# A change to a kernel

A Trainium2 kernel in raw Bass. Each change is traced through the code before it is run; then its result is given, and at the end why.

## The inputs

From the reference program:

~~~python
kernel_name = 'mk_gps_d2_gnn_r32_5e556d'
~~~

The reference program's inputs, by name, type and shape:

~~~text
x: float32 [3125, 256]
src: int32 [50000]
dst: int32 [50000]
edge_type_8: int32 [50000]
L0_gnn_W0: float32 [256, 512]
L0_gnn_b0: float32 [256]
L0_gnn_W1: float32 [256, 512]
L0_gnn_b1: float32 [256]
L0_mix_wq: float32 [256, 256]
L0_mix_bq: float32 [256]
L0_mix_wk: float32 [256, 256]
L0_mix_bk: float32 [256]
L0_mix_wv: float32 [256, 256]
L0_mix_bv: float32 [256]
L0_mix_wo: float32 [256, 256]
L0_mix_bo: float32 [256]
L0_ffn_Wr: float32 [256, 8]
L0_ffn_br: float32 [8]
L0_ffn_W1: float32 [8, 256, 256]
L0_ffn_b1: float32 [8, 256]
L0_ffn_g1: float32 [8, 256]
L0_ffn_be1: float32 [8, 256]
L0_ffn_m1: float32 [8, 256]
L0_ffn_v1: float32 [8, 256]
L0_ffn_W2: float32 [8, 256, 256]
L0_ffn_b2: float32 [8, 256]
L0_ffn_g2: float32 [8, 256]
L0_ffn_be2: float32 [8, 256]
L0_ffn_m2: float32 [8, 256]
L0_ffn_v2: float32 [8, 256]
L0_ffn_Wo: float32 [8, 256, 256]
L0_ffn_bo: float32 [8, 256]
L1_gnn_weight: float32 [8, 256, 256]
L1_gnn_bias: float32 [256]
L1_mix_w_qkv: float32 [256, 1536]
L1_mix_w_out: float32 [512, 256]
L1_mix_b_out: float32 [256]
L1_ffn_Wg: float32 [256, 8]
L1_ffn_bg: float32 [8]
L1_ffn_bias: float32 [8]
L1_ffn_W1: float32 [8, 256, 512]
L1_ffn_b1: float32 [8, 512]
L1_ffn_W2: float32 [8, 512, 256]
L1_ffn_b2: float32 [8, 256]
~~~

## The kernel

This version passes the check below. Parts that the changes do not touch are left out, as marked.

~~~python
from contextlib import ExitStack
import concourse.bass as bass
from concourse import mybir
P = 128
N = 3125
D = 256
E = 50000
NT = (N + P - 1) // P
LAST = N - (NT - 1) * P
GT = 4
NG = NT // GT
EP = 125
EC = E // EP
CH = 32
PART = 8
HOTS = 16
LOADS = 8
UNIT = CH // 2
NCH = (E + NT * (P - 1)) // P
TURNS = (NCH + CH - 1) // CH
SLOTS = TURNS * CH
ROW = D + 4
DS = D + 2
NE = 8
HW = 512
# ... lines 26 to 28 left out
COLS = 4
HCOLS = 2
# ... lines 31 to 36 stand in the diff
F16 = mybir.dt.float16
I32 = mybir.dt.int32
U32 = mybir.dt.uint32
# ... lines 40 to 42 left out
ds = bass.ds
class Steps:
    def __init__(self, eng, sem):
        self.eng, self.sem, self.base = eng, sem, 0
        self.t = self.per = self.k = 0
    def did(self, ins):
        ins.then_inc(self.sem, 1)
        self.k += 1
    def count(self):
        return self.t * self.per + (self.base + self.k)
    def wait(self):
        self.eng.wait_ge(self.sem, self.count())
    def link(self, ins):
        self.did(ins)
        self.wait()
    def turn(self, t, per):
        if not self.per:
            self.base, self.k = self.base + self.k, 0
        assert not self.per or self.k == self.per, (self.k, self.per)
        self.t, self.per, self.k = t, per, 0
    def ended(self, turns):
        assert self.k == self.per, (self.k, self.per)
        self.base, self.t, self.per, self.k = self.base + turns * self.per, 0, 0, 0
def tiles(eng):
    with eng.Fori(0, NT // 2) as i:
        for s in range(2):
            yield i * 2 + s, s
    yield NT - 1, 0
def groups(eng):
    with eng.Fori(0, NG) as g:
        yield g, GT
    yield NG, NT - NG * GT
def turns(eng):
# ... lines 76 to 81 stand in the diff
        work[s % UNIT](i * 2 + u, u)
def program(nc, T, out, stop=None):
    with ExitStack() as ctx:
        def sb(name, shape, dt=F32):
            return ctx.enter_context(nc.sbuf_tensor(name, shape, dt))
        def sem(name):
            return ctx.enter_context(nc.semaphore(name))
        def dram(name, shape):
            return nc.dram_tensor(name, shape, F32, kind="Internal").ap()
        bank = [ctx.enter_context(nc.psum_tensor(f"bank{i}", [P, 512], F32)) for i in range(8)]
# ... lines 92 to 97 stand in the diff
        STAT = sb("STAT", [P, NT * 6])
        MV = sb("MV", [P, 8, NT])
        IDX = [sb(f"IDX{i}", [P, SLOTS], I32) for i in range(2)]
        LOC = [sb(f"LOC{i}", [P, SLOTS]) for i in range(2)]
        TIL = [sb(f"TIL{i}", [P, SLOTS], I32) for i in range(2)]
        idxb = sb("idxb", [P, CH], I32)
        ident = sb("ident", [P, P])
        tri = sb("tri", [P, P])
        trin = sb("trin", [P, P])
        ones = sb("ones", [P, P])
        zeros = sb("zeros", [P, 512])
        iotai = sb("iotai", [P, SLOTS], I32)
# ... lines 110 to 116 stand in the diff
            n = 1
            for k in shape:
                n *= k
            v = arena[:, at:at + n]
            if len(shape) == 2:
                return v.rearrange("p (a b) -> p a b", b=shape[1])
            if len(shape) == 3:
                return v.rearrange("p (a b c) -> p a b c", b=shape[1], c=shape[2])
            return v
# ... lines 126 to 136 left out
        DT = view(AGG, 4096, (4, P))
        MP = view(AGG, 4608, (4, D))
        WEFF = view(AGG, 5632, (2, D))
# ... lines 140 to 156 stand in the diff
        tmpf = [AGG[:, 3600 + 400 * i:4000 + 400 * i] for i in range(6)]
        moves = [AGG[:, 4400:6000], WA[:, 10368:11968]]
# ... lines 159 to 163 left out
        cnt = small[:, 0:NT]
# ... lines 165 to 167 left out
        xin = [RA[:, 256 * s:256 * s + 256] for s in range(2)]
        xT = [view(RA, 512 + 256 * s, (2, P)) for s in range(2)]
# ... lines 170 to 184 left out
        xg = view(RA, 0, (2, GT * P))
        xgin = view(RA, 1024, (GT, D))
        h1 = [view(RA, 2048 + 1024 * s, (2, GT * P)) for s in range(2)]
# ... lines 188 to 196 stand in the diff
        pool_step, dve_step, act_step = sem("pool_step"), sem("dve_step"), sem("act_step")
        phase = sem("phase")
# ... lines 199 to 210 stand in the diff
        perm_ready, perm_used, perm_done = sem("perm_ready"), sem("perm_used"), sem("perm_done")
        idx_ready, hot_ready = sem("idx_ready"), sem("hot_ready")
        gathered = [sem(f"gathered{s}") for s in range(CH)]
        summed = sem("summed")
        added = sem("added")
        class Barrier:
            def __init__(self, eng):
                self.eng, self.n = eng, 0
            def __call__(self):
                self.n += 1
                self.eng.drain().then_inc(phase, 1)
                self.eng.wait_ge(phase, 5 * self.n)
        S = {n: sem(n) for n in (
            "c1_m c2_r c2_d c1_in c1_T c1_xT c1_p c1_v c1_kb c1_e c1_kf c1_kv kv_done "
# ... lines 225 to 240 stand in the diff
        def wait_alone(eng, signal, value):
            if not isinstance(value, int):
                value = eng.to_reg(value)
                eng.wait_ge(consts, 6)
            eng.wait_ge(signal, value)
        block = ctx.enter_context(nc.Block())
        @block.sync
        def _(sp):
# ... lines 249 to 257 left out
            for i, n in enumerate(("L0_mix_bk", "L0_mix_bv", "L0_mix_bo", "L0_gnn_b0", "L0_gnn_b1", "L1_gnn_bias", "L1_mix_b_out")):
                sp.dma_start(bias[:, i, :], T[n].partition_broadcast(P)).then_inc(w_in, 16)
            sp.dma_start(bq[:, :], T["bq"]).then_inc(w_in, 16)
# ... lines 261 to 278 stand in the diff
            sp.dma_start(table1.rearrange("(t p) d -> p t d", p=P),
                         XN[:, :].rearrange("p (t d) -> p t d", d=ROW)[:, :, 0:D]).then_inc(stored, 16)
            sp.wait_ge(stored, 32)
            barrier()
# ... lines 283 to 294 stand in the diff
                rows = LAST if isinstance(t, int) else P
                sp.wait_ge(S["g_ha"], t * 2 + 2 + 1)
                sp.wait_ge(S["g_hd"], t * 2 + 2 + 1)
# ... lines 298 to 301 left out
                sp.dma_start(src, ho[s][0:rows, :].rearrange("p (r d) -> p r d", r=NE)).then_inc(hall_stored[s], 16)
            sp.wait_ge(hall_stored[0], 16 * 14)
            sp.wait_ge(hall_stored[1], 16 * 13)
# ... lines 305 to 319 stand in the diff
            pool.memset(X[:, (NT - 1) * D:(NT + 1) * D], 0.0).then_inc(x_pad, 1)
# ... lines 321 to 329 stand in the diff
                               pattern=[[1, P]], channel_multiplier=-1).then_inc(consts, 1)
            pool.affine_select(out=trin[:, :], in_=ones[:, :], compare_op=ALU.is_ge, fill=0.0, base=0,
                               pattern=[[1, P]], channel_multiplier=-1).then_inc(consts, 1)
            for _ in range(2):
                barrier()
            def gather(layer, table, cols):
                with pool.Fori(0, TURNS) as i:
                    for q in range(CH // PART):
                        wait_alone(pool, idx_ready, (i + TURNS * layer) * (CH // PART) + (q + 1))
                        for s in range(q * PART, (q + 1) * PART):
                            pool.indirect_dma_start(out=ring[:, s, 0:cols], out_offset=None, in_=table,
                                                    in_offset=bass.IndirectOffsetOnAxis(ap=idxb[:, s:s + 1], axis=0)
# ... lines 342 to 345 left out
            barrier()
            gather(1, table1[:, :], D)
# ... lines 348 to 355 stand in the diff
            st = Steps(dve, dve_step)
            for name, k in CREDIT["dve"].items():
                dve.sem_inc(S[name], k)
            dve.sem_inc(added, PSB)
            def stats(n):
# ... lines 361 to 375 left out
                st.did(dve.scalar_tensor_tensor(MV[:, 4, :], MV[:, 0, :], -1.0, MV[:, 1, :], ALU.mult, ALU.mult))
            def norm(dst, t):
# ... lines 378 to 384 stand in the diff
                st.turn(t, 1)
# ... lines 386 to 391 stand in the diff
                m = [moves[n][0:EP, EC * k:EC * (k + 1)] for k in range(4)]
# ... lines 393 to 429 stand in the diff
                st.link(dve.tensor_scalar(g[4], g[2], 7, None, ALU.logical_shift_right))
                st.did(dve.tensor_copy(m[0], g[3]))
# ... lines 432 to 464 left out
            with dve.Fori(0, EC // COLS) as i:
                for s in range(COLS):
# ... lines 467 to 473 stand in the diff
                dve.wait_ge(std_ready, 2 + k)
                st.link(dve.reciprocal(sc[:, 2 * k, :], sc[:, 2 * k + 1, :]))
# ... lines 476 to 529 left out
                dve.tensor_tensor(vb[s][:, 0:D], p[:, D:2 * D], bias[:, 1, :], ALU.add).then_inc(S["c1_v"], 1)
# ... lines 531 to 534 left out
                dve.scalar_tensor_tensor(kf[s], kb[s], 0.0, mb[s], ALU.max, ALU.add).then_inc(S["c1_kf"], 1)
# ... lines 536 to 545 left out
                dve.scalar_tensor_tensor(kf[s], eb[s], 1.0, kb[s], ALU.min, ALU.add).then_inc(S["c2_qf"], 1)
# ... lines 547 to 559 left out
                dve.tensor_tensor(xt(t), xt(t), bank[4][:, D:2 * D], ALU.add).then_inc(S["c2_x"], 1)
# ... lines 561 to 563 left out
                dve.tensor_tensor(xt(t), xt(t), bank[3][:, 0:D], ALU.add).then_inc(S["i_x"], 1)
# ... lines 565 to 571 left out
                    dve.tensor_scalar(nb[s], AGG[:, ds(t * DS, D)], MV[:, 3, ds(t, 1)], None, ALU.mult).then_inc(S["d_nb"], 1)
# ... lines 573 to 581 left out
                        dve.tensor_scalar(XN[:, ds(t * ROW, D)], mb[s], 0.0, None, ALU.max).then_inc(S["d_u"], 1)
                    else:
                        dve.scalar_tensor_tensor(xt(t), mb[s], 0.0, xt(t), ALU.max, ALU.add).then_inc(S["d_u"], 1)
# ... lines 585 to 607 left out
            def x_add(g, n_tiles, e, scale, psum_banks, sig_y, sig_acc, sig_b):
                dve.wait_ge(S[sig_y], g * NE + (e + READY))
                if e == 0:
                    dve.wait_ge(S[sig_b], g + 2)
                else:
                    dve.wait_ge(S[sig_acc], g * NE + (e + 1))
                for j in range(n_tiles):
                    x_ = xt(g * GT + j)
                    ins = dve.scalar_tensor_tensor(x_, bank[psum_banks + j // 2][:, (j % 2) * D:(j % 2 + 1) * D],
                                                   scale[:, j * NE + e:j * NE + e + 1], x_, ALU.mult, ALU.add)
                ins.then_inc(S[sig_acc], 1)
# ... lines 619 to 663 left out
                dve.tensor_scalar(rs[:, 16:32], rs[:, 0:16], 1.0 / HEAD1, LN_EPS, ALU.mult, ALU.add).then_inc(S["g_var"], 1)
# ... lines 665 to 668 left out
                    dve.tensor_copy(ho[s][:, q * 512:(q + 1) * 512], bank[2 + q][:, :]).then_inc(S["g_hd"], 1)
# ... lines 670 to 679 left out
            dve.tensor_scalar(DT[64:P, :, 64:P], b1[64:P, :, 64:P], 1.0 / N, None, ALU.mult).then_inc(S["g_dtr"], 1)
            dve.wait_ge(S["g_mp"], 1)
            for h in range(2):
# ... lines 683 to 741 stand in the diff
            for name, k in CREDIT["act"].items():
                act.sem_inc(S[name], k)
# ... lines 744 to 848 left out
            for t, s in tiles(act):
# ... lines 850 to 864 left out
                act.activation(rs[:, 48:64], rs[:, 16:32], ACT.Sqrt).then_inc(S["g_std"], 1)
            barrier()
# ... lines 867 to 888 stand in the diff
            barrier = Barrier(pe)
            for name, k in CREDIT["pe"].items():
# ... lines 891 to 897 left out
            def column(c, b, A, R):
                pe.wait_ge(perm_ready, c + 1)
# ... lines 900 to 917 stand in the diff
                    with pe.Fori(0, EC // COLS) as i:
# ... lines 919 to 922 left out
            def transpose(dst, src):
                for k in range(src.shape[-1] // P):
                    mm = pe.transpose(dst[:, k * P:(k + 1) * P], src[:, k * P:(k + 1) * P], ident[:, :])
                return mm
# ... lines 927 to 1046 left out
                def first(e):
                    for m in range(2):
                        pe.wait_ge(S["f_h1"], g * 16 + (2 * e + m + FREE))
                        for k in range(2):
                            mm = pe.matmul(bank[2 + m][:, 0:W], w1[:, e, k, m * P:(m + 1) * P], xg[:, k, 0:W],
                                           start=(k == 0), stop=(k == 1))
                        mm.then_inc(S["f_l1"], 1)
                def second(e):
                    pe.wait_ge(S["f_h1"], g * 16 + (2 * e + 1 + READY))
                    for m in range(2):
                        pe.wait_ge(S["f_h2"], g * 16 + (2 * e + m + FREE))
                        for k in range(2):
                            mm = pe.matmul(bank[m][:, 0:W], w2[:, e, k, m * P:(m + 1) * P], h1[e % 2][:, k, 0:W],
                                           start=(k == 0), stop=(k == 1))
                        mm.then_inc(S["f_l2"], 1)
# ... lines 1062 to 1133 left out
                                   start=(p == 0), stop=(p == 3))
            mm.then_inc(S["g_we"], 1)
            barrier()
# ... lines 1137 to 1186 stand in the diff
    import concourse.bacc as _bacc
    from concourse import mybir as _mybir
    from concourse.bass_utils import run_bass_kernel_spmd as _run
# ... lines 1190 to 1202 stand in the diff
    for name, v in laid.items():
        v = _np.ascontiguousarray(v)
        arrays[f"in_{name}"] = v
        T[name] = nc.dram_tensor(f"in_{name}", v.shape, _mybir.dt.from_np(v.dtype), kind="ExternalInput").ap()
# ... lines 1207 to 1210 left out
~~~

## The check

Each version is built for the chip and then run in the instruction-level simulator with its race detector on. The run must end, and the outputs must be finite and agree with the reference within bounds. A version can fail by a data race, a semaphore race, a deadlock, NaN or inf, wrong values, a read of memory that it has not written, or a refusal by the build. The simulator fills memory that was never written with NaN and refuses most reads of bytes that still belong to an earlier tile. The race detector takes semaphore waits and drains, with what follows from them, as order. Queue order serves between TensorE's matmuls and transposes, except in the row-tile case below; on another engine it does not order a compute instruction's write after an earlier compute instruction's read, whatever the distance. It also counts as data races, when nothing orders them, two engines on one PSUM bank and 32-partition quadrant, reads included; two matmuls from different row tiles of one tiling mode into one bank and quadrant; and two Pool instructions in which different Q7 cores both read or both write the same 16 partitions, the cores being counted from each operand's start partition. A wait on an engine's compute instruction covers its earlier compute instructions. Most reads of SBUF or PSUM bytes last written under another tensor's name are refused, padding included.

## Change 1, to the kernel above

~~~diff
--- before.py
+++ after.py
@@ -31,6 +31,15 @@
 CPT = 16
 C0 = TURNS * CPT
 assert TURNS == NT // 2 + 1 and EC - C0 == (TURNS - 1) * CPT
+TOP = 2
+ITEMS = TOP * NT
+XCH = (TOP * N + NE * (P - 1)) // P
+assert XCH % 2 == 0
+DUMP = XCH * P
+XSLOTS = XCH + 2
+WST = 1024
+BST = HW + D
+OG = 5
 LN_EPS = 1e-5
 BN_EPS = 1e-3
 F32 = mybir.dt.float32
@@ -76,6 +85,12 @@
     with eng.Fori(0, TURNS - 1) as i:
         yield i, 2
     yield TURNS - 1, 1
+def chunks(eng):
+    yield 0, 0, 0, 0, 0
+    with eng.Fori(0, XCH // 2 - 1) as i:
+        yield i * 2 + 1, 1, i, i, i + 1
+        yield i * 2 + 2, 0, i, i + 1, i + 1
+    yield XCH - 1, 1, XCH // 2 - 1, XCH // 2 - 1, XCH // 2
 def beside(work, i, tiles_here, s):
     u = s // UNIT
     if u < tiles_here and s % UNIT in work:
@@ -92,6 +107,8 @@
         table0 = dram("table0", (NT * P, ROW))
         table1 = dram("table1", (NT * P, D))
         hall = dram("hall", (NE * N, D))
+        xs = dram("xs", (XSLOTS * P, D))
+        ys = dram("ys", (XCH * P, D))
         X = sb("X", [P, (NT + 1) * D])
         XN = sb("XN", [P, NT * ROW])
         AGG = sb("AGG", [P, (NT + 1) * DS])
@@ -110,7 +127,7 @@
         iota = sb("iota", [P, SLOTS])
         iota16 = sb("iota16", [P, SLOTS], F16)
         bias = sb("bias", [P, 9, D])
-        small = sb("small", [P, 256])
+        small = sb("small", [P, 384])
         WA = sb("WA", [P, 16384])
         RA = sb("RA", [P, 7296])
         def view(arena, at, shape):
@@ -140,17 +157,16 @@
         v1 = view(WA, 0, (NE, 2, HW))
         v2 = view(WA, 8192, (NE, 4, D))
         bo_e = sb("bo_e", [NE, D])
-        b2_e = sb("b2_e", [NE, D])
         wr0 = sb("wr0", [P, 2, NE])
         wg1 = sb("wg1", [P, 2, NE])
         gate_b = sb("gate_b", [P, 3, NE])
         bn = sb("bn", [P, 10, 2 * NE])
         sc = sb("sc", [P, 4, 2 * NE])
-        hb = sb("hb", [P, NE * 4])
+        beyond = sb("beyond", [P, 1])
+        rowi = sb("rowi", [P, 1], I32)
         bq = sb("bq", [P, 2])
         kvbd = sb("kvbd", [P, 2, D + NE])
         oh = view(WA, 0, (NT, EC))
-        zrow = AGG[:, 0:400]
         pos = AGG[:, 400:800]
         scan = [AGG[:, 800:1200], AGG[:, 1200:1600]]
         tmpi = [AGG[:, 1600 + 400 * i:2000 + 400 * i].bitcast(I32) for i in range(5)]
@@ -188,9 +204,20 @@
         h2 = [view(RA, 4096 + 1024 * s, (2, GT * P)) for s in range(2)]
         rt = view(RA, 6144, (8, GT * NE))
         wT = RA[0:NE, 6400:6400 + GT * P]
-        hw = [view(RA, 2048 + 2048 * s, (4, GT * P)) for s in range(2)]
-        rt1 = view(RA, 6144, (10, GT * NE))
-        wT1 = RA[0:NE, 6500:6500 + GT * P]
+        hs = [RA[:, 1024 + 512 * s:1536 + 512 * s] for s in range(2)]
+        hT = [view(RA, 2048 + 512 * s, (4, P)) for s in range(2)]
+        yo = [RA[:, 3072 + 256 * s:3328 + 256 * s] for s in range(2)]
+        logits, best = view(RA, 3600, (NT, NE)), view(RA, 3800, (NT, NE))
+        bestat = RA[:, 4000:4200].bitcast(U32).rearrange("p (t e) -> p t e", e=NE)
+        chosen = view(RA, 4200, (TOP, NT))
+        mask = view(RA, 4300, (NE, ITEMS))
+        rank = [RA[:, 4700 + 50 * s:4700 + 50 * s + ITEMS] for s in range(2)]
+        ipos = RA[:, 4800:4800 + ITEMS]
+        item_to = IDX[0][:, 0:ITEMS]
+        item_from = IDX[0][:, 64:64 + ITEMS]
+        wexp, bexp = TIL[0], TIL[1]
+        eb1 = view(AGG, 0, (NE, BST))
+        yr = [view(XN, 0, (NT, ROW)), view(RA, 0, (NT, D))]
         def xt(t):
             return X[:, ds(t * D, D)]
         consts = sem("consts")
@@ -199,12 +226,13 @@
         x_in = sem("x_in")
         edges_in = sem("edges_in")
         w_in = sem("w_in")
-        w2_in = sem("w2_in")
-        w3_in = sem("w3_in")
         stored = sem("stored")
         hall_stored = [sem(f"hall_stored{s}") for s in range(2)]
         out_stored = sem("out_stored")
         x_pad = sem("x_pad")
+        xs_zeroed, scattered = sem("xs_zeroed"), sem("scattered")
+        xs_in = [sem(f"xs_in{s}") for s in range(2)]
+        ys_stored = [sem(f"ys_stored{s}") for s in range(2)]
         var_ready, std_ready = sem("var_ready"), sem("std_ready")
         counts_ready, prefix_ready = sem("counts_ready"), sem("prefix_ready")
         nch_ready, chend_ready, ge_ready, til_ready = (sem(n) for n in ("nch_ready", "chend_ready", "ge_ready", "til_ready"))
@@ -225,16 +253,15 @@
             "c2_in c2_T c2_xT c2_q c2_qb c2_e c2_qf c2_n c2_o c2_oT c2_oTs c2_y c2_x "
             "d_in d_nb d_T d_cT d_y d_u "
             "f_in f_T f_xT f_r f_rm f_re f_w f_wT f_wTs f_b f_bx f_l1 f_h1 f_l2 f_h2 f_y f_acc "
-            "wkv_c g_in g_c g_T g_xT g_kvp g_h g_ha g_hd g_sq g_var g_std g_kc g_vc g_dt g_dtr g_mp g_mps g_we g_wes "
-            "i_in i_T i_xT i_y i_x "
-            "j_in j_T j_xT j_r j_d j_e j_oh j_w j_wT j_wTs j_b j_bx j_l1 j_h1 j_y j_acc").split()}
+            "wkv_c g_in g_c g_T g_xT g_kvp g_h g_ha g_hd g_sq g_var g_std g_kc g_vc g_dt g_dtr g_mp g_mps g_we "
+            "i_in i_T i_xT i_y i_x r_in r_d r_e items_ready e_T e_xT e_l1 e_h e_Th e_hT e_l2 e_y x_done").split()}
         CREDIT = {
             "act": {"c1_in": 2, "c1_xT": 2, "c1_e": 2, "c2_in": 2, "c2_xT": 2, "c2_oTs": 2, "d_in": 2, "d_cT": 2,
-                    "f_h1": 2, "f_h2": 2, "g_vc": 1, "g_ha": 1, "j_xT": 1, "g_xT": 2, "i_xT": 2, "j_h1": 2},
+                    "f_h1": 2, "f_h2": 2, "g_vc": 1, "g_ha": 1, "g_xT": 2, "i_in": 2, "i_xT": 2, "e_xT": 2, "e_hT": 2},
             "pe": {"c1_T": 2, "c1_p": 2, "c1_kv": 2, "c2_T": 2, "c2_q": 2, "c2_n": 2, "c2_oT": 2, "c2_y": 2,
-                   "d_T": 2, "d_y": 2, "f_l2": 3, "f_T": 1, "g_dt": 1, "g_h": 5, "j_T": 1, "f_l1": 1, "j_l1": 1, "f_y": 2, "g_T": 2, "i_T": 2, "i_y": 2, "j_y": 2},
-            "dve": {"c1_v": 2, "c1_kf": 2, "c2_qf": 2, "c2_o": 2, "c2_x": 2, "d_nb": 2, "d_u": 2, "g_in": 2, "i_in": 2,
-                    "g_var": 1, "f_bx": 1, "f_acc": 1, "g_kc": 1, "g_hd": 1, "j_bx": 1, "j_acc": 1,
+                   "d_T": 2, "d_y": 2, "f_l2": 3, "f_T": 1, "g_dt": 1, "g_h": 5, "f_l1": 1, "f_y": 2, "g_T": 2, "i_T": 2, "i_y": 2, "e_T": 2, "e_l1": 2, "e_Th": 2, "e_l2": 2},
+            "dve": {"c1_v": 2, "c1_kf": 2, "c2_qf": 2, "c2_o": 2, "c2_x": 2, "d_nb": 2, "d_u": 2, "g_in": 2,
+                    "g_var": 1, "f_bx": 1, "f_acc": 1, "g_kc": 1, "g_hd": 1, "e_h": 2, "e_y": 2,
                     "i_x": 2},
         }
         FREE, READY = 1, 3
@@ -261,18 +288,20 @@
             for i, n in enumerate(("L0_ffn_br", "L1_ffn_bg", "L1_ffn_bias")):
                 sp.dma_start(gate_b[:, i, :], T[n].partition_broadcast(P)).then_inc(w_in, 16)
             sp.dma_start(bn[:, :, :], T["bn"]).then_inc(w_in, 16)
-            sp.dma_start(hb[:, :], T["hb"]).then_inc(w_in, 16)
             sp.dma_start(bo_e[:, :], T["L0_ffn_bo"]).then_inc(w_in, 16)
-            sp.dma_start(b2_e[:, :], T["L1_ffn_b2"]).then_inc(w_in, 16)
             sp.dma_start(wr0[:, :, :], T["L0_ffn_Wr"].rearrange("(k p) n -> p k n", p=P)).then_inc(w_in, 16)
             sp.dma_start(wg1[:, :, :], T["L1_ffn_Wg"].rearrange("(k p) n -> p k n", p=P)).then_inc(w_in, 16)
             for dst, n in ((gw[0], "W0T"), (gw[1], "W1T"), (wkv0[:, :, 0:D], "L0_mix_wk"), (wkv0[:, :, D:2 * D], "L0_mix_wv"),
                            (wq0, "L0_mix_wq"), (wo0, "L0_mix_wo")):
                 sp.dma_start(dst, T[n].rearrange("(k p) n -> p k n", p=P)).then_inc(w_in, 16)
+            sp.wait_ge(consts, 1)
+            sp.dma_start(xs.rearrange("(c p) d -> p c d", p=P), zeros[:, 0:D].unsqueeze(1).to_broadcast([P, XSLOTS, D])
+                         ).then_inc(xs_zeroed, 16)
             barrier()
             sp.dma_start(table0.rearrange("(t p) d -> p t d", p=P),
                          XN[:, :].rearrange("p (t d) -> p t d", d=ROW)).then_inc(stored, 16)
             sp.wait_ge(stored, 16)
+            sp.wait_ge(xs_zeroed, 16)
             barrier()
             barrier()
             barrier()
@@ -283,12 +312,12 @@
             barrier()
             for e in range(NE):
                 for dst, n in ((w1, "L0_ffn_W1"), (w2, "L0_ffn_W2"), (wo, "L0_ffn_Wo")):
-                    sp.dma_start(dst[:, e, :, :], T[n][e].rearrange("(k p) n -> p k n", p=P)).then_inc(w2_in, 16)
-            sp.wait_ge(w2_in, 16 * 3 * NE)
+                    sp.dma_start(dst[:, e, :, :], T[n][e].rearrange("(k p) n -> p k n", p=P)).then_inc(w_in, 16)
+            sp.wait_ge(w_in, 16 * (21 + 3 * NE))
             barrier()
             for dst, n in ((wr, "WrT"), (wkv1, "wkv"), (wqT1, "wqT"), (wout1, "L1_mix_w_out")):
-                sp.dma_start(dst, T[n].rearrange("(k p) n -> p k n", p=P)).then_inc(w3_in, 16)
-            sp.wait_ge(w3_in, 64)
+                sp.dma_start(dst, T[n].rearrange("(k p) n -> p k n", p=P)).then_inc(w_in, 16)
+            sp.wait_ge(w_in, 16 * (25 + 3 * NE))
             barrier()
             hall_v = hall.rearrange("(r n) d -> n r d", n=N)
             for t, s in tiles(sp):
@@ -305,15 +334,35 @@
             barrier()
             barrier()
             for e in range(NE):
-                sp.dma_start(v1[:, e, :, :], T["L1_ffn_W1"][e].rearrange("(k p) n -> p k n", p=P)).then_inc(w3_in, 16)
-                sp.dma_start(v2[:, e, :, :], T["L1_ffn_W2"][e].rearrange("(k p) n -> p k n", p=P)).then_inc(w3_in, 16)
-            sp.wait_ge(w3_in, 64 + 16 * 2 * NE)
-            barrier()
-            barrier()
-            sp.dma_start(out[0:(NT - 1) * P, :].rearrange("(t p) d -> p t d", p=P),
-                         X[:, 0:(NT - 1) * D].rearrange("p (t d) -> p t d", d=D)).then_inc(out_stored, 16)
+                sp.dma_start(v1[:, e, :, :], T["L1_ffn_W1"][e].rearrange("(k p) n -> p k n", p=P)).then_inc(w_in, 16)
+                sp.dma_start(v2[:, e, :, :], T["L1_ffn_W2"][e].rearrange("(k p) n -> p k n", p=P)).then_inc(w_in, 16)
+                sp.dma_start(eb1[:, e, 0:HW], T["L1_ffn_b1"][e].partition_broadcast(P)).then_inc(w_in, 16)
+                sp.dma_start(eb1[:, e, HW:BST], T["L1_ffn_b2"][e].partition_broadcast(P)).then_inc(w_in, 16)
+            sp.wait_ge(w_in, 16 * (25 + 7 * NE))
+            barrier()
+            for s in range(2):
+                sp.sem_inc(ys_stored[s], 16)
+                sp.dma_start(xin[s], xs[s * P:(s + 1) * P, :]).then_inc(xs_in[s], 16)
+            for c, s, before, now, after in chunks(sp):
+                if not (isinstance(c, int) and c == XCH - 1):
+                    sp.wait_ge(S["e_T"], c + READY)
+                    sp.dma_start(xin[s], xs[ds(c * P + 2 * P, P), :]).then_inc(xs_in[s], 16)
+                if not (isinstance(c, int) and c == 0):
+                    sp.wait_ge(S["e_y"], c + (READY - 1))
+                    sp.dma_start(ys[ds(c * P - P, P), :], yo[1 - s]).then_inc(ys_stored[1 - s], 16)
+            sp.wait_ge(S["e_y"], XCH - 1 + READY)
+            sp.dma_start(ys[(XCH - 1) * P:XCH * P, :], yo[1]).then_inc(ys_stored[1], 16)
+            for s in range(2):
+                sp.wait_ge(xs_in[s], 16 * (XCH // 2 + 1 - s))
+                sp.wait_ge(ys_stored[s], 16 * (XCH // 2 + 1))
+            barrier()
+            for g in range(NT // OG):
+                sp.wait_ge(S["x_done"], g + 1)
+                a, b = g * OG, min((g + 1) * OG, NT - 1)
+                sp.dma_start(out[a * P:b * P, :].rearrange("(t p) d -> p t d", p=P),
+                             X[:, a * D:b * D].rearrange("p (t d) -> p t d", d=D)).then_inc(out_stored, 16)
             sp.dma_start(out[(NT - 1) * P:N, :], X[0:LAST, (NT - 1) * D:NT * D]).then_inc(out_stored, 16)
-            sp.wait_ge(out_stored, 32)
+            sp.wait_ge(out_stored, 16 * (NT // OG + 1))
         @block.gpsimd
         def _(pool):
             barrier = Barrier(pool)
@@ -321,9 +370,10 @@
             pool.memset(ident[:, :], 0.0).then_inc(pool_step, 1)
             pool.memset(ones[:, :], 1.0).then_inc(pool_step, 1)
             pool.memset(zeros[:, :], 0.0).then_inc(consts, 1)
+            pool.iota(rowi[:, :], pattern=[[0, 1]], base=0, channel_multiplier=1).then_inc(pool_step, 1)
             pool.memset(XN[:, :], 1.0).then_inc(consts, 1)
             pool.iota(iotai[:, :], pattern=[[1, SLOTS]], base=0, channel_multiplier=0).then_inc(consts, 1)
-            pool.wait_ge(pool_step, 2)
+            pool.wait_ge(pool_step, 3)
             pool.affine_select(out=ident[:, :], in_=ident[:, :], compare_op=ALU.not_equal, fill=1.0, base=0,
                                pattern=[[-1, P]], channel_multiplier=1).then_inc(consts, 1)
             pool.affine_select(out=tri[:, :], in_=ones[:, :], compare_op=ALU.is_gt, fill=0.0, base=0,
@@ -348,8 +398,21 @@
             for _ in range(4):
                 barrier()
             gather(2, hall[:, :], D)
-            for _ in range(3):
-                barrier()
+            barrier()
+            pool.wait_ge(S["items_ready"], 1)
+            for k in range(TOP):
+                for t in range(NT):
+                    pool.indirect_dma_start(out=xs, out_offset=bass.IndirectOffsetOnAxis(ap=item_to[:, k * NT + t:k * NT + t + 1], axis=0),
+                                            in_=XN[:, t * ROW:t * ROW + D], in_offset=None).then_inc(scattered, 16)
+            pool.wait_ge(scattered, 16 * ITEMS)
+            barrier()
+            barrier()
+            for g in range(NT // OG):
+                for t in range(g * OG, (g + 1) * OG):
+                    for k in range(TOP):
+                        pool.indirect_dma_start(out=yr[k][:, t, 0:D], out_offset=None, in_=ys,
+                                                in_offset=bass.IndirectOffsetOnAxis(ap=item_from[:, k * NT + t:k * NT + t + 1], axis=0)
+                                                ).then_inc(gathered[g], 16)
         @block.vector
         def _(dve):
             barrier = Barrier(dve)
@@ -378,7 +441,9 @@
                 return dve.tensor_scalar(dst, xt(t), MV[:, 0, ds(t, 1)], MV[:, 1, ds(t, 1)], ALU.subtract, ALU.mult)
             dve.wait_ge(consts, 6)
             st.did(dve.tensor_copy(iota[:, :], iotai[:, :]))
-            st.link(dve.tensor_copy(iota16[:, :], iotai[:, :]))
+            st.did(dve.tensor_copy(iota16[:, :], iotai[:, :]))
+            dve.wait_ge(pool_step, 3)
+            st.link(dve.tensor_scalar(beyond[:, :], rowi[:, :], float(LAST), 16.0, ALU.is_ge, ALU.mult))
             dve.wait_ge(x_in, 32)
             stats(1)
             with dve.Fori(0, NT) as t:
@@ -386,6 +451,29 @@
                 st.did(norm(XN[:, ds(t * ROW, D)], t))
             st.ended(NT)
             barrier()
+            def starts(n, bins, slots):
+                c = [small[:, 32 * k:32 * k + bins] for k in range(1, 6)]
+                ci = [small[:, 256 + 32 * k:256 + 32 * k + bins].bitcast(I32) for k in range(2)]
+                r, ri = small[0:bins, 224:226], small[0:bins, 320:322].bitcast(I32)
+                st.wait()
+                dve.drain().then_inc(counts_ready, 1)
+                dve.wait_ge(prefix_ready, n + 1)
+                st.link(dve.tensor_scalar(ci[0], bank[0][:, 32:32 + bins], float(P - 1), None, ALU.add))
+                st.link(dve.tensor_scalar(ci[1], ci[0], 7, None, ALU.logical_shift_right))
+                st.link(dve.tensor_copy(c[0], ci[1]))
+                st.link(dve.tensor_tensor_scan(c[1], c[0], zeros[:, 0:bins], 0.0, ALU.add, ALU.add))
+                st.link(dve.tensor_tensor(c[2], c[1], c[0], ALU.subtract))
+                st.link(dve.scalar_tensor_tensor(c[3], c[2], float(P), bank[0][:, 0:bins], ALU.mult, ALU.add))
+                st.link(dve.tensor_scalar(c[4], c[3], -1.0, None, ALU.add))
+                st.link(dve.tensor_scalar(ri[:, 0:1], bank[0][0:bins, 64:65], float(P - 1), None, ALU.add))
+                st.link(dve.tensor_scalar(ri[:, 1:2], ri[:, 0:1], 7, None, ALU.logical_shift_right))
+                dve.tensor_copy(r[:, 0:1], ri[:, 1:2]).then_inc(nch_ready, 1)
+                dve.wait_ge(chend_ready, n + 1)
+                st.link(dve.tensor_copy(r[:, 1:2], bank[0][0:bins, 66:67]))
+                dve.tensor_scalar(RA[0:bins, 3000:3000 + slots], iota[0:bins, 0:slots], r[:, 1:2], None,
+                                  ALU.is_ge).then_inc(ge_ready, 1)
+                dve.wait_ge(til_ready, n + 1)
+                return c[4]
             def place(n):
                 key, other = edges[n][0:EP, :], edges[1 - n][0:EP, :]
                 f = [a[0:EP, :] for a in tmpf]
@@ -393,37 +481,17 @@
                 g = [a[0:EP, :] for a in tmpi]
                 st.did(dve.tensor_scalar(g[0], key, 7, None, ALU.logical_shift_right))
                 st.did(dve.tensor_scalar(g[1], key, P - 1, None, ALU.bitwise_and))
-                st.link(dve.memset(zrow, 0.0))
                 st.did(dve.tensor_copy(f[0], g[0]))
                 st.link(dve.tensor_copy(f[1], g[1]))
                 for b in range(NT):
                     st.did(dve.tensor_scalar(oh[0:EP, b, :], f[0], float(b), 0.0, ALU.is_equal, ALU.add,
                                              accum_out=cnt[0:EP, b:b + 1]))
-                st.wait()
-                dve.drain().then_inc(counts_ready, 1)
-                dve.wait_ge(prefix_ready, n + 1)
-                ti = tmpi[2][:, 0:NT]
-                c = [small[:, 32 * k:32 * k + NT] for k in range(1, 6)]
-                st.link(dve.tensor_scalar(ti, bank[0][:, 32:32 + NT], float(P - 1), None, ALU.add))
-                st.link(dve.tensor_scalar(tmpi[3][:, 0:NT], ti, 7, None, ALU.logical_shift_right))
-                st.link(dve.tensor_copy(c[0], tmpi[3][:, 0:NT]))
-                st.link(dve.tensor_tensor_scan(c[1], c[0], zrow[:, 0:NT], 0.0, ALU.add, ALU.add))
-                st.link(dve.tensor_tensor(c[2], c[1], c[0], ALU.subtract))
-                st.link(dve.scalar_tensor_tensor(c[3], c[2], float(P), bank[0][:, 0:NT], ALU.mult, ALU.add))
-                st.link(dve.tensor_scalar(c[4], c[3], -1.0, None, ALU.add))
-                st.link(dve.tensor_scalar(tmpi[2][0:NT, 40:41], bank[0][0:NT, 64:65], float(P - 1), None, ALU.add))
-                st.link(dve.tensor_scalar(tmpi[3][0:NT, 40:41], tmpi[2][0:NT, 40:41], 7, None, ALU.logical_shift_right))
-                dve.tensor_copy(small[0:NT, 224:225], tmpi[3][0:NT, 40:41]).then_inc(nch_ready, 1)
-                dve.wait_ge(chend_ready, n + 1)
-                st.link(dve.tensor_copy(small[0:NT, 225:226], bank[0][0:NT, 66:67]))
-                dve.tensor_scalar(RA[0:NT, 3000:3000 + SLOTS], iota[0:NT, :], small[0:NT, 225:226], None,
-                                  ALU.is_ge).then_inc(ge_ready, 1)
-                dve.wait_ge(til_ready, n + 1)
+                c = starts(n, NT, SLOTS)
                 st.did(dve.tensor_scalar(TIL[n][:, :], bank[1][:, 0:SLOTS], float((DS, D)[n]), None, ALU.mult))
                 st.link(dve.memset(pos, 0.0))
                 for b in range(NT):
-                    st.link(dve.tensor_tensor_scan(scan[b % 2][0:EP, :], oh[0:EP, b, :], zrow[0:EP, :],
-                                                   c[4][0:EP, b:b + 1], ALU.add, ALU.add))
+                    st.link(dve.tensor_tensor_scan(scan[b % 2][0:EP, :], oh[0:EP, b, :], zeros[0:EP, 0:EC],
+                                                   c[0:EP, b:b + 1], ALU.add, ALU.add))
                     st.link(dve.copy_predicated(pos[0:EP, :], oh[0:EP, b, :].bitcast(I32), scan[b % 2][0:EP, :]))
                 st.link(dve.tensor_copy(g[2], pos[0:EP, :]))
                 st.did(dve.tensor_scalar(g[3], g[2], P - 1, None, ALU.bitwise_and))
@@ -467,7 +535,7 @@
                     column(0, i * COLS + s, i * COLS + (s + 1), permA[s], permR[s])
             moved(0, bank[2], bank[3])
             place(1)
-            dve.wait_ge(w_in, 16 * 23)
+            dve.wait_ge(w_in, 16 * 21)
             for k in range(2):
                 b, g, be, m, v = (bn[:, 5 * k + j, :] for j in range(5))
                 dve.tensor_scalar(sc[:, 2 * k, :], v, BN_EPS, None, ALU.add).then_inc(var_ready, 1)
@@ -683,59 +751,72 @@
                 ins = dve.tensor_copy(MP[:, 2 * h:2 * h + 2, :].rearrange("p a b -> p (a b)"), bank[2 + h][:, :])
             ins.then_inc(S["g_mps"], 1)
             dve.wait_ge(S["g_we"], 1)
-            dve.tensor_copy(WEFF.rearrange("p a b -> p (a b)"), bank[4][:, :]).then_inc(S["g_wes"], 1)
+            dve.tensor_copy(WEFF.rearrange("p a b -> p (a b)"), bank[4][:, :])
             barrier()
             aggregate(2, X, D, D, [0, 1, 4, 5], {6: x_plus}, (6, S["i_x"]))
             dve.wait_ge(added, 3 * SLOTS + PSB)
             stats(6)
             barrier()
-            barrier()
-            for g, T_ in groups(dve):
-                st.turn(g, 7)
-                dve.wait_ge(S["j_T"], g + 1)
-                for j in range(T_):
-                    ins = norm(xgin[:, j, :], g * GT + j)
-                ins.then_inc(S["j_in"], 1)
-                dve.wait_ge(S["j_r"], g + 1)
-                n = T_ * NE
-                r = [rt1[:, k, :] for k in range(10)]
-                v = [a[:, 0:n].rearrange("p (t e) -> p t e", e=NE) for a in r]
-                st.did(dve.tensor_tensor(v[0], bank[6][:, 0:n].rearrange("p (t e) -> p t e", e=NE),
-                                         gate_b[:, 1:2, :].to_broadcast([P, T_, NE]), ALU.add))
-                wait_alone(dve, st.sem, st.count())
-                for j in range(T_):
-                    ins = dve.max(r[1][:, j * NE:(j + 1) * NE], r[0][:, j * NE:(j + 1) * NE])
-                st.did(ins)
-                wait_alone(dve, st.sem, st.count())
-                for j in range(T_):
-                    ins = dve.max_index(r[2][:, j * NE:(j + 1) * NE].bitcast(U32), r[1][:, j * NE:(j + 1) * NE],
-                                        r[0][:, j * NE:(j + 1) * NE])
-                st.link(ins)
-                st.did(dve.tensor_copy(r[3][:, 0:n], r[2][:, 0:n].bitcast(U32)))
-                dve.tensor_tensor(r[4][:, 0:T_], v[1][:, :, 1], v[1][:, :, 0], ALU.subtract).then_inc(S["j_d"], 1)
-                dve.wait_ge(S["j_e"], g + 1)
-                st.link(dve.tensor_scalar(r[6][:, 0:T_], r[5][:, 0:T_], 1.0, None, ALU.add))
-                st.link(dve.reciprocal(r[7][:, 0:T_], r[6][:, 0:T_]))
-                st.link(dve.tensor_tensor(r[7][:, GT:GT + T_], r[7][:, 0:T_], r[5][:, 0:T_], ALU.mult))
-                for j in range(T_):
-                    dve.tensor_scalar(r[8][:, j * NE:(j + 1) * NE], iota[:, 0:NE], r[3][:, j * NE:j * NE + 1], r[7][:, j:j + 1],
-                                      ALU.is_equal, ALU.mult)
-                    ins = dve.tensor_scalar(r[9][:, j * NE:(j + 1) * NE], iota[:, 0:NE], r[3][:, j * NE + 1:j * NE + 2],
-                                            r[7][:, GT + j:GT + j + 1], ALU.is_equal, ALU.mult)
-                ins.then_inc(S["j_oh"], 1)
-                dve.wait_ge(S["j_oh"], g + 1)
-                dve.tensor_tensor(r[8][:, 0:n], r[8][:, 0:n], r[9][:, 0:n], ALU.add).then_inc(S["j_w"], 1)
-                dve.wait_ge(S["j_wT"], g + 1)
-                dve.tensor_copy(wT1[:, 0:T_ * P], bank[7][0:NE, 0:T_ * P]).then_inc(S["j_wTs"], 1)
-                dve.wait_ge(S["j_b"], g + 1)
-                for j in range(T_):
-                    x_ = xt(g * GT + j)
-                    ins = dve.tensor_tensor(x_, x_, bank[6 + j // 2][:, (j % 2) * D:(j % 2 + 1) * D], ALU.add)
-                ins.then_inc(S["j_bx"], 1)
-                for e in range(NE):
-                    x_add(g, T_, e, rt1[:, 8, :], 4, "j_y", "j_acc", "j_bx")
-            st.ended(NG + 1)
-            barrier()
+            with dve.Fori(0, NT) as t:
+                norm(XN[:, ds(t * ROW, D)], t).then_inc(S["r_in"], 1)
+            dve.wait_ge(S["i_y"], 2 * NT + 2)
+            st.link(dve.tensor_tensor(logits, bank[2][:, 0:NT * NE].rearrange("p (t e) -> p t e", e=NE),
+                                      gate_b[:, 1:2, :].to_broadcast([P, NT, NE]), ALU.add))
+            for t in range(NT):
+                st.did(dve.max(best[:, t, :], logits[:, t, :]))
+            st.wait()
+            for t in range(NT):
+                st.did(dve.max_index(bestat[:, t, :], best[:, t, :], logits[:, t, :]))
+            dve.tensor_tensor(MV[:, 4, :], best[:, :, 1], best[:, :, 0], ALU.subtract).then_inc(S["r_d"], 1)
+            st.wait()
+            for k in range(TOP):
+                st.did(dve.tensor_copy(chosen[:, k, :], bestat[:, :, k]))
+            st.wait()
+            st.link(dve.tensor_tensor(chosen[:, :, NT - 1], chosen[:, :, NT - 1], beyond[:, :].to_broadcast([P, TOP]), ALU.add))
+            dve.wait_ge(S["r_e"], 1)
+            st.link(dve.tensor_scalar(MV[:, 6, :], MV[:, 5, :], 1.0, None, ALU.add))
+            st.link(dve.reciprocal(MV[:, 2, :], MV[:, 6, :]))
+            st.did(dve.tensor_tensor(MV[:, 3, :], MV[:, 2, :], MV[:, 5, :], ALU.mult))
+            items = chosen.rearrange("p k t -> p (k t)")
+            for e in range(NE):
+                st.did(dve.tensor_scalar(mask[:, e, :], items, float(e), 0.0, ALU.is_equal, ALU.add, accum_out=small[:, e:e + 1]))
+            c = starts(2, NE, XSLOTS)
+            st.did(dve.tensor_scalar(wexp[:, 0:XSLOTS], bank[1][:, 0:XSLOTS], float(NE - 1), float(WST), ALU.min, ALU.mult))
+            st.did(dve.tensor_scalar(bexp[:, 0:XSLOTS], bank[1][:, 0:XSLOTS], float(NE - 1), float(BST), ALU.min, ALU.mult))
+            st.link(dve.memset(ipos, float(DUMP)))
+            for e in range(NE):
+                st.link(dve.tensor_tensor_scan(rank[e % 2], mask[:, e, :], zeros[:, 0:ITEMS], c[:, e:e + 1], ALU.add, ALU.add))
+                st.link(dve.copy_predicated(ipos, mask[:, e, :].bitcast(I32), rank[e % 2]))
+            dve.tensor_copy(item_to, ipos).then_inc(S["items_ready"], 1)
+            st.did(dve.tensor_scalar(item_from, ipos, float(DUMP - 1), None, ALU.min))
+            barrier()
+            def out_bias(d, s, before, start):
+                dve.wait_ge(S["e_l2"], d + READY)
+                dve.wait_ge(ys_stored[s], before * 16 + 16)
+                dve.tensor_tensor(yo[s], bank[6 + s][:, 0:D], AGG[:, ds(start + HW, D)], ALU.add).then_inc(S["e_y"], 1)
+            for c, s, before, now, after in chunks(dve):
+                at, span = (0, 1) if isinstance(c, int) and c == 0 else (c - 1, 2)
+                _, b = nc.values_load_multi_w_load_instructions(
+                    bexp[0:1, ds(at, span)], engines=[mybir.EngineType.DVE], min_val=0, max_val=(NE - 1) * BST,
+                    skip_runtime_bounds_check_because="a minimum with the last expert's start bounds it")
+                dve.wait_ge(S["e_l1"], c + READY)
+                dve.wait_ge(S["e_Th"], c + FREE)
+                dve.tensor_tensor(hs[s], bank[2 + s][:, :], AGG[:, ds(b[-1], HW)], ALU.add).then_inc(S["e_h"], 1)
+                if not (isinstance(c, int) and c == 0):
+                    out_bias(c - 1, 1 - s, before, b[0])
+            out_bias(XCH - 1, 1, XCH // 2 - 1, b[-1])
+            barrier()
+            for g in range(NT // OG):
+                dve.wait_ge(gathered[g], 16 * (3 * TURNS + TOP * OG))
+                for k in range(TOP):
+                    for t in range(g * OG, (g + 1) * OG):
+                        x_ = xt(t)
+                        ins = dve.scalar_tensor_tensor(x_, yr[k][:, t, 0:D], MV[:, 2 + k, t:t + 1], x_, ALU.mult, ALU.add)
+                        if (k, t) != (TOP - 1, g * OG + OG - 1):
+                            st.did(ins)
+                    if k < TOP - 1:
+                        st.wait()
+                ins.then_inc(S["x_done"], 1)
         @block.scalar
         def _(act):
             barrier = Barrier(act)
@@ -867,22 +948,31 @@
             gathering({0: attn_in})
             std(6, MV[:, 2, :], MV[:, 7, :])
             barrier()
-            barrier()
-            for g, T_ in groups(act):
-                act.wait_ge(S["j_T"], g + 2)
-                act.wait_ge(S["j_l1"], g * 32 + 1)
-                for k in range(2):
-                    ins = act.copy(xg[:, k, 0:T_ * P], bank[k][:, 0:T_ * P])
-                ins.then_inc(S["j_xT"], 1)
-                act.wait_ge(S["j_d"], g + 1)
-                act.activation(rt1[:, 5, 0:T_], rt1[:, 4, 0:T_], ACT.Exp).then_inc(S["j_e"], 1)
-                for e in range(NE):
-                    for m in range(4):
-                        act.wait_ge(S["j_l1"], g * 32 + (4 * e + m + 2))
-                        if m == 0:
-                            act.wait_ge(S["j_y"], g * NE + (e + FREE))
-                        act.activation(hw[e % 2][:, m, 0:T_ * P], bank[2 + m % 2][:, 0:T_ * P], ACT.Relu,
-                                       bias=hb[:, 4 * e + m:4 * e + m + 1]).then_inc(S["j_h1"], 1)
+            def gate_in(t, s):
+                act.wait_ge(S["r_in"], t + 1)
+                wait_alone(act, S["i_T"], t + (NT + FREE))
+                act.copy(xin[s], XN[:, ds(t * ROW, D)]).then_inc(S["i_in"], 1)
+            gate_in(0, 0)
+            for t, s in tiles(act):
+                if not isinstance(t, int):
+                    gate_in(t + 1, 1 - s)
+                act.wait_ge(S["i_T"], t + (NT + READY))
+                act.wait_ge(S["i_y"], t + (NT + FREE))
+                act.copy(xT[s].rearrange("p a b -> p (a b)"), bank[s][:, 0:D]).then_inc(S["i_xT"], 1)
+            act.wait_ge(S["r_d"], 1)
+            act.activation(MV[:, 5, :], MV[:, 4, :], ACT.Exp).then_inc(S["r_e"], 1)
+            barrier()
+            def x_T(d, s):
+                act.wait_ge(S["e_T"], d + READY)
+                act.wait_ge(S["e_l1"], d + FREE)
+                act.copy(xT[s].rearrange("p a b -> p (a b)"), bank[s][:, 0:D]).then_inc(S["e_xT"], 1)
+            x_T(0, 0)
+            for c, s, before, now, after in chunks(act):
+                if not (isinstance(c, int) and c == XCH - 1):
+                    x_T(c + 1, 1 - s)
+                act.wait_ge(S["e_Th"], c + READY)
+                act.wait_ge(S["e_l2"], c + FREE)
+                act.activation(hT[s].rearrange("p a b -> p (a b)"), bank[4 + s][:, :], ACT.Relu).then_inc(S["e_hT"], 1)
             barrier()
         @block.tensor
         def _(pe):
@@ -900,18 +990,20 @@
                 for k in range(2):
                     mm = pe.matmul(bank[b + k][:, 0:SLOTS], A[0:EP, k * P:(k + 1) * P], R[0:EP, :], start=False, stop=False)
                 mm.then_inc(perm_used, 1)
-            for n in range(2):
+            def starts(n, rows, bins, slots):
                 pe.wait_ge(counts_ready, n + 1)
-                b0 = bank[0]
-                pe.matmul(b0[:, 0:NT], tri[0:EP, :], cnt[0:EP, :], start=True, stop=True)
-                pe.matmul(b0[:, 32:32 + NT], ones[0:EP, :], cnt[0:EP, :], start=True, stop=True)
-                pe.matmul(b0[0:NT, 64:65], cnt[0:EP, :], ones[0:EP, 0:1], start=True, stop=True).then_inc(prefix_ready, 1)
+                b0, c = bank[0], small[0:rows, 0:bins]
+                pe.matmul(b0[:, 0:bins], tri[0:rows, :], c, start=True, stop=True)
+                pe.matmul(b0[:, 32:32 + bins], ones[0:rows, :], c, start=True, stop=True)
+                pe.matmul(b0[0:bins, 64:65], c, ones[0:rows, 0:1], start=True, stop=True).then_inc(prefix_ready, 1)
                 pe.wait_ge(nch_ready, n + 1)
-                pe.matmul(b0[0:NT, 66:67], trin[0:NT, 0:NT], small[0:NT, 224:225], start=True, stop=True
+                pe.matmul(b0[0:bins, 66:67], trin[0:bins, 0:bins], small[0:bins, 224:225], start=True, stop=True
                           ).then_inc(chend_ready, 1)
                 pe.wait_ge(ge_ready, n + 1)
-                pe.matmul(bank[1][:, 0:SLOTS], ones[0:NT, :], RA[0:NT, 3000:3000 + SLOTS], start=True, stop=True
+                pe.matmul(bank[1][:, 0:slots], ones[0:bins, :], RA[0:bins, 3000:3000 + slots], start=True, stop=True
                           ).then_inc(til_ready, 1)
+            for n in range(2):
+                starts(n, EP, NT, SLOTS)
                 if n == 0:
                     pe.wait_ge(perm_ready, 1)
                     close(2, start=True, stop=False)
@@ -1137,50 +1229,50 @@
             aggregate(2, D, [0, 1, 4, 5], {1: attn_T, 4: attn_out})
             barrier()
             barrier()
-            for g, T_ in groups(pe):
-                W = T_ * P
-                pe.wait_ge(S["j_in"], g + 1)
-                pe.wait_ge(S["j_xT"], g + 1)
+            def gate_T(t, s):
+                pe.wait_ge(S["i_in"], t + (NT + READY))
+                pe.wait_ge(S["i_xT"], t + (NT + FREE))
+                transpose(bank[s], xin[s]).then_inc(S["i_T"], 1)
+            gate_T(0, 0)
+            for t, s in tiles(pe):
+                if not isinstance(t, int):
+                    gate_T(t + 1, 1 - s)
+                pe.wait_ge(S["i_xT"], t + (NT + READY))
                 for k in range(2):
-                    for j in range(T_):
-                        mm = pe.transpose(bank[k][:, j * P:(j + 1) * P], xgin[:, j, k * P:(k + 1) * P], ident[:, :])
-                mm.then_inc(S["j_T"], 1)
-                pe.wait_ge(S["j_xT"], g + 2)
-                pe.wait_ge(S["j_bx"], g + 1)
-                for j in range(T_):
-                    for k in range(2):
-                        mm = pe.matmul(bank[6][:, j * NE:(j + 1) * NE], xg[:, k, j * P:(j + 1) * P], wg1[:, k, :],
-                                       start=(k == 0), stop=(k == 1))
-                mm.then_inc(S["j_r"], 1)
-                def first(e):
-                    for m in range(4):
-                        pe.wait_ge(S["j_h1"], g * 32 + (4 * e + m + FREE))
-                        for k in range(2):
-                            mm = pe.matmul(bank[2 + m % 2][:, 0:W], v1[:, e, k, m * P:(m + 1) * P], xg[:, k, 0:W],
-                                           start=(k == 0), stop=(k == 1))
-                        mm.then_inc(S["j_l1"], 1)
-                def second(e):
-                    pe.wait_ge(S["j_h1"], g * 32 + (4 * e + 3 + READY))
-                    pe.wait_ge(S["j_acc"], g * NE + e + 1)
-                    for j in range(T_):
-                        for k in range(4):
-                            mm = pe.matmul(bank[4 + j // 2][:, (j % 2) * D:(j % 2 + 1) * D], hw[e % 2][:, k, j * P:(j + 1) * P],
-                                           v2[:, e, k, :], start=(k == 0), stop=(k == 3))
-                    mm.then_inc(S["j_y"], 1)
-                first(0)
-                pe.wait_ge(S["j_w"], g + 1)
-                for j in range(T_):
-                    mm = pe.transpose(bank[7][0:NE, j * P:(j + 1) * P], rt1[:, 8, j * NE:(j + 1) * NE], ident[:, :])
-                mm.then_inc(S["j_wT"], 1)
-                pe.wait_ge(S["j_wTs"], g + 1)
-                for j in range(T_):
-                    mm = pe.matmul(bank[6 + j // 2][:, (j % 2) * D:(j % 2 + 1) * D], wT1[:, j * P:(j + 1) * P], b2_e[:, :],
-                                   start=True, stop=True)
-                mm.then_inc(S["j_b"], 1)
-                for e in range(NE):
-                    if e + 1 < NE:
-                        first(e + 1)
-                    second(e)
+                    mm = pe.matmul(bank[2][:, ds(t * NE, NE)], xT[s][:, k, :], wg1[:, k, :], start=(k == 0), stop=(k == 1))
+                mm.then_inc(S["i_y"], 1)
+            starts(2, P, NE, XSLOTS)
+            barrier()
+            def xs_T(d, s, uses):
+                pe.wait_ge(xs_in[s], uses * 16 + 16)
+                pe.wait_ge(S["e_xT"], d + FREE)
+                transpose(bank[s], xin[s]).then_inc(S["e_T"], 1)
+            def second(d, s, start):
+                pe.wait_ge(S["e_hT"], d + READY)
+                pe.wait_ge(S["e_y"], d + FREE)
+                for k in range(4):
+                    mm = pe.matmul(bank[6 + s][:, 0:D], hT[s][:, k, :], WA[:, ds(start + (NE * WST + D * k), D)],
+                                   start=(k == 0), stop=(k == 3))
+                mm.then_inc(S["e_l2"], 1)
+            xs_T(0, 0, 0)
+            for c, s, before, now, after in chunks(pe):
+                at, span = (0, 1) if isinstance(c, int) and c == 0 else (c - 1, 2)
+                _, w = nc.values_load_multi_w_load_instructions(
+                    wexp[0:1, ds(at, span)], engines=[mybir.EngineType.PE], min_val=0, max_val=(NE - 1) * WST,
+                    skip_runtime_bounds_check_because="a minimum with the last expert's start bounds it")
+                pe.wait_ge(S["e_xT"], c + READY)
+                pe.wait_ge(S["e_h"], c + FREE)
+                for k in range(2):
+                    mm = pe.matmul(bank[2 + s][:, :], xT[s][:, k, :], WA[:, ds(w[-1] + HW * k, HW)], start=(k == 0), stop=(k == 1))
+                mm.then_inc(S["e_l1"], 1)
+                if not (isinstance(c, int) and c == XCH - 1):
+                    xs_T(c + 1, 1 - s, after)
+                if not (isinstance(c, int) and c == 0):
+                    second(c - 1, 1 - s, w[0])
+                pe.wait_ge(S["e_h"], c + READY)
+                pe.wait_ge(S["e_hT"], c + FREE)
+                transpose(bank[4 + s], hs[s]).then_inc(S["e_Th"], 1)
+            second(XCH - 1, 1, w[-1])
             barrier()
 def kernel(**inputs):
     import numpy as _np
@@ -1190,13 +1282,12 @@
     a = {k: _np.asarray(v) for k, v in inputs.items()}
     cols = lambda v: v.reshape(-1, P).T
     laid = {k: v for k, v in a.items() if not k.startswith("L0_ffn_") or k[7:] in ("W1", "W2", "Wo", "Wr", "br", "bo")}
-    for k in ("L0_gnn_W0", "L0_gnn_W1", "L1_gnn_weight", "L1_mix_w_qkv", "L1_ffn_b1"):
+    for k in ("L0_gnn_W0", "L0_gnn_W1", "L1_gnn_weight", "L1_mix_w_qkv"):
         del laid[k]
     laid["W0T"], laid["W1T"] = a["L0_gnn_W0"].T, a["L0_gnn_W1"].T
     laid["WrT"] = a["L1_gnn_weight"].reshape(NE * D, D).T
     laid["wkv"], laid["wqT"] = a["L1_mix_w_qkv"][:, HW:], a["L1_mix_w_qkv"][:, :HW].T
     laid["bq"] = cols(laid.pop("L0_mix_bq"))
-    laid["hb"] = cols(a["L1_ffn_b1"])
     laid["bn"] = _np.stack([cols(a["L0_ffn_" + n + k]) for k in "12" for n in ("b", "g", "be", "m", "v")], 1)
     nc = _bacc.Bacc("TRN2", target_bir_lowering=False, num_devices=1)
     arrays, T = {}, {}
~~~

### Trace

1. The diff, in order.
- Constants: NT=25, LAST=53, ITEMS=50, XCH=7266//128=56, DUMP=7168, XSLOTS=58.
- `chunks`: a generator of expert chunks with slot and use counts.
- DRAM: `xs` and `ys`. `small` widens to 384.
- SBUF: `b2_e`, `hb` and `zrow` go; `beyond` and `rowi` come; new views lie in RA, IDX, TIL, AGG and XN.
- Semaphores: w2_in and w3_in merge into w_in; xs_zeroed, scattered, xs_in, ys_stored, r_*, e_* and x_done come; credits change.
- SP: zeroes xs, recounts w_in, loads eb1, runs chunk loads and stores, and stores the output in groups.
- Pool: iota, scatters and final gathers.
- DVE, ACT, PE: `starts` becomes shared; gating, sorting and expert chunks replace the groups loop.
- Host: `hb` is dropped.

2. Does the w_in count hold after the removals? The printed loads give 7 biases, bq, 3 gate_b, bn, bo_e, wr0, wg1 and 6 weights: 7+1+3+1+1+1+1+6=21. Later loads add 24, then 4, then 32. The waits `21 + 3 * NE`=45, `25 + 3 * NE`=49 and `25 + 7 * NE`=81 agree, each being the full sum of what was issued.

3. Does SP read `zeros` early? `sp.wait_ge(consts, 1)` precedes the xs DMA. The first consts increment on Pool is attached to `pool.memset(zeros[:, :], 0.0)`. XSLOTS=58 rows of 256 per partition fill 7424 rows. The later `xs_zeroed` wait stands before a barrier, and the scatters come after it.

4. Does `beyond` see `rowi`? Pool steps are ident 1, ones 2, rowi 3, and DVE waits `pool_step, 3`. Good. The value is 16.0 on partitions 53 and above, so the padded rows of tile 24 match no expert.

5. `small` in `starts`: c lies at 32..184, r at 224:226, ci at 256 and 288 (up to 313), ri at 320:322, inside 384. Bank 0 columns 0:25, 32:57, 64 and 66 match the PE side. `zeros` has 512 columns, and EC=400 fits. These calls keep the counts n+1 for n=0,1,2.

6. Chunk counts. `chunks` yields 0, then i=0..26 giving 1..54, then 55. xs_in[0] receives the prefill and c=0,2,..,54: 29 loads, and SP waits 16*29. xs_in[1] receives 1+27=28, and SP waits 16*28. For the PE, chunk 1 waits 16, chunk 2 waits 32, chunk 55 has uses=27 and waits 448=16*28. For ys_stored, d=0 and d=1 wait 16 (the credit), d=2 waits 32, d=55 waits 448=16+27*16. These close.

7. eb1 spans AGG columns 0..6143 of 6708, over WEFF at 5632. Is WEFF still read when the load lands? SP's load comes after the barrier which ends aggregate(2) (call it B), so the WEFF reads are over. XN being rewritten by DVE after B and scattered by Pool is ordered by items_ready, whose producer follows the norms on DVE.

8. Scatter rows: 75 padded partitions of tile 24 all go to row 7168, for k=0 and for k=1. Could these duplicate writes count as a race? The Trainium skill's DMA page says that in a plain scatter a repeated row keeps one writer's data. Rows from 7168 on are read only by the unused prefetch at c=54. Whether the detector follows indirect addresses between the two DMAs is not settled by the code. They are issued only after items_ready, a fact needed below.

9. The barrier structure decides whether that point is reached. `Barrier` makes each engine increment phase and wait for 5*n, so all five need the same sequence. From the end of aggregate(2) in the old code: DVE has `barrier()`, `barrier()`, groups, `barrier()`: B, C, D. ACT has the same three. PE has aggregate, `barrier()`, `barrier()`, groups, `barrier()`. SP has a barrier, the v1/v2 loads, then two barriers. Pool has three after gather(2). All agree at three.

10. New code. DVE: one old `barrier()` after stats(6) is removed; B, gating, `barrier()`, chunks, `barrier()`: three. ACT: one removed likewise, then B, gating, barrier, chunks, barrier: three. Pool: `barrier()`, scatters, `barrier()`, `barrier()`: three. SP: B, loads, barrier, chunks, barrier: three.

11. PE: does its hunk also drop one? Its context lines are `aggregate(2, D, ...)`, `barrier()`, `barrier()`, both unmarked. The first removed line is `for g, T_ in groups(pe):`. After `starts(2, P, NE, XSLOTS)` a `barrier()` is added, and the closing one stays. The header says 50 old lines; 43 removed and 7 context lines give 50, so the two barriers are truly kept. PE has four: B, one more, one after starts, one at the end.

12. Run it. At B let phase reach 5n. PE at once drains, adds 1 and waits for 5(n+1) before `gate_T(0, 0)`. SP can load and arrive: 2. Pool waits `items_ready` ≥ 1, which DVE increments only after the sort. DVE finishes its norms and waits `S["i_y"]` ≥ 2*25+2=52; credit 2 plus 25 from aggregate gives 27, and the other 25 come from PE's gating matmuls. ACT copies tiles 0 and 1 (i_T=27 meets 26 and 27), then needs i_T ≥ 28, which only gate_T(0) supplies. DVE, ACT and Pool therefore never reach their next barrier; phase stops at 5n+2 and PE never gets 5(n+1).

13. Could another PE line offset this? The other PE hunk only turns the sort matmuls into `starts`, with no barrier. The omitted lines are untouched and balanced with the other engines before.

14. Weighing: the possible dump-row race of step 8 lies behind items_ready and is never reached. The extra PE barrier blocks every schedule. The forecast is that the run stops with all five engines waiting at the start of the gating phase of layer 1.

Verdict before the run: it deadlocks (chance of passing: 3 in 100).

### Result

The version failed with a data race.

~~~text
RaceCondition: Single-core race (core 0)
READ(AGG) without proper synchronization with prior op WRITE(AGG) which is DVE instruction #63, but this READ is only synchronized with DVE instructions through #62.
Prior Instruction I-1100 : DVE TensorScalarPtr wait:S[edges_in]>=48 out=[dt.int32@AGG_set+1600:[[6708, 125], [1, 400]]] in=[dt.int32@RA_set:[[7296, 125], [1, 400]], 7] op0=AluOpType.logical_shift_right reverse0=False op1=AluOpType.bypass reverse1=False apply_transpose=False is_tensor_scalar_addr=False is_scalar_tensor_tensor=False is_tensor_tensor_scan=False negate_second_output=False  update:S[dve_step]++1
Current Instruction I-1102 : DVE TensorCopy out=[dt.float32@AGG_set+3600:[[6708, 125], [1, 400]]] in=[dt.int32@AGG_set+1600:[[6708, 125], [1, 400]]]  update:S[dve_step]++1
~~~

## Trying a fix

The message pairs I-1102, reading `AGG` at offset 1600 as int32, with write I-1100 there: in `place`, `dve.tensor_copy(f[0], g[0])` consumes `g[0]`. That write is DVE instruction #63, but the read is synchronized only through #62. Both shifts are only `st.did`; the removed `st.link(dve.memset(zrow, 0.0))` supplied the wait covering `g[0]` and `g[1]`. Linking the `g[1]` instruction supplies it again: both copies need both results, and no memset has to return. Behind this lies the deadlock of steps 11 and 12: after `aggregate(2, ...)` PE has four barriers, DVE, ACT, SP and Pool three. One of PE's two adjacent barriers must go, because gating must run between the first and second common barriers, and the one after `starts` is needed.

~~~diff
--- before.py
+++ after.py
@@ -481,5 +481,5 @@
                 g = [a[0:EP, :] for a in tmpi]
                 st.did(dve.tensor_scalar(g[0], key, 7, None, ALU.logical_shift_right))
-                st.did(dve.tensor_scalar(g[1], key, P - 1, None, ALU.bitwise_and))
+                st.link(dve.tensor_scalar(g[1], key, P - 1, None, ALU.bitwise_and))
                 st.did(dve.tensor_copy(f[0], g[0]))
                 st.link(dve.tensor_copy(f[1], g[1]))
@@ -1229,5 +1229,4 @@
             aggregate(2, D, [0, 1, 4, 5], {1: attn_T, 4: attn_out})
             barrier()
-            barrier()
             def gate_T(t, s):
                 pe.wait_ge(S["i_in"], t + (NT + READY))
~~~

The link waits for the full DVE count, so both integer results are complete before either copy; `did` and `link` each count one, so no total moves. PE then has three barriers, like the others, and `gate_T(0, 0)` can start. The chunk credits and DMA counts close on paper. The remaining risk is what the race hid: the repeated dump row 7168 in the scatters, the register loads, and left-out lines around the new phases. Chance of passing: 72 in 100.

The patched version failed with a data race.

~~~text
RaceCondition: Single-core race (core 0)
WRITE(xs) without proper synchronization with prior op WRITE(xs) that updates scattered to 400, but this WRITE only waited on scattered >= 0. Both are SDMA packets (numbered per (queue, engine) ring, over the whole run, in the order their producers registered them): prior is packets on SWDGE queue 0 (qPoolDynamic) engines 5,6,7,8,9,10,11,12,13,14,15 (#1272 on engine 0); current is packets on SWDGE queue 0 (qPoolDynamic) engines 5,6,7,8,9,10,11,12,13,14,15 (#1297 on engine 0): the two DMAs spray these bytes over their engines differently (or the simulator does not know which engine moves which  [cut]
[cut]
~~~

### A second try, on top of the first

The run shows the `AGG` race gone and the gating phase passed; a fault they hid, weighed in step 8, now shows. The printed message, cut at its end, pairs two writes of `xs`. The prior brings `scattered` to 400 = 16 * 25, so it is the scatter of k=0, t=24; the current one, packet #1297 against #1272, is 25 later: k=1, t=24. `beyond` adds 16.0 to both choices of the 75 padded partitions there, so `ipos` stays `DUMP` and both DMAs write row 7168. The change's scatter loop waits only after all 50, and nothing orders writes over the engines. The second pass has to wait for the first. All other items have distinct rows, so one wait per pass suffices and keeps the layout.

~~~diff
--- before.py
+++ after.py
@@ -405,5 +405,5 @@
                     pool.indirect_dma_start(out=xs, out_offset=bass.IndirectOffsetOnAxis(ap=item_to[:, k * NT + t:k * NT + t + 1], axis=0),
                                             in_=XN[:, t * ROW:t * ROW + D], in_offset=None).then_inc(scattered, 16)
-            pool.wait_ge(scattered, 16 * ITEMS)
+                pool.wait_ge(scattered, 16 * NT * (k + 1))
             barrier()
             barrier()
~~~

The wait moves into the loop over k: 400 after the first pass, 800 after the second, each the full sum issued so far, so no partial count can satisfy it. The second pass's increments are ordered after the first wait, and the last wait equals the old one. The repeats within one DMA passed unreported at k=0. The chunk phase and the final gathers have not yet been reached, and may still hide a fault. Chance of passing: 77 in 100.

The patched version passed the check.

The run confirms that the patched version passes; it was not run on a chip. Removing PE's `barrier()` was never tested alone. The repair cures the reported races with more order than needed: only the two scatters of t=24 share a row, yet the whole second pass waits, so the passes lose their overlap. Separate dump rows per k would avoid that. Repeats of row 7168 within one DMA remain, unread by any result. The first try's "both copies need both results" is false: `f[0]` needs `g[0]`, and `f[1]` needs `g[1]`. Its "Both shifts" is also wrong: `g[0]` comes from a shift and `g[1]` from a `bitwise_and`.

## Why change 1 failed

For the DVE race the rule is that queue order does not make a read after a write safe, as the Trainium skill's vector engine page says. Before the change, the `link` on the memset waited on the Steps count and so covered the writes of both `g[0]` and `g[1]`.

For `xs` the rule is that a write after an earlier DMA's write is ordered neither within one ring nor across engines; a wait for the full completion count orders it. Before the change there was no `xs`.

Harm on a chip is unclear for the first. The page measured stale reads between consecutive DVE ops and found that one intervening op removed them; exactly one op stands between each of the two writes and its reader here. It also reports that AWS's compiler treats the case as needing a semaphore. For the second, the contested row feeds only the unused prefetch, so its order changes no result.

The trace in hindsight. Step 1 recorded only that `zrow` goes, and step 5 turned to `small` and `zeros` for the shared `starts`. No step visited the head of `place`. The removed memset was taken as the loss of a buffer, not of a wait. The race is met in `place(0)`, long before the gating phase.

Step 14 therefore ranked the faults wrongly: the PE barrier cannot be met first. The barrier finding of steps 9 to 12 recounts correctly, and the patched version does not have the extra barrier. The deadlock itself was never seen in a run, because the race stopped the version earlier and the first try mended both together.

Step 8 named the right row and then left the question open. The rule it quoted concerns repeats within one DMA, while the reported pair lay in two DMAs. That the data is unread does not order the writes, and `items_ready` orders both scatters after DVE, not one after the other. The only wait on `scattered` stood after all 50, which the printed loop showed.

To carry over. When a raw kernel drops a DVE instruction issued through a helper that also waits, list every earlier access that the wait covered and find the wait or drain that now orders each later conflicting access after it. Do so from the start of the program onward, before ranking a later deadlock first. Where padded items of several scatters share a dump row, look for a full-count wait between those DMAs, or give each DMA its own rows, even if nobody uses the data.
